# A change to a kernel

A Trainium2 kernel in Tile for eight cores. Each change is traced through the code before it is run; then its result is given, and at the end why.

## The inputs

From the reference program:

~~~python
kernel_name = 'mk_prb_d1_jaxref_r4_d640e3'
~~~

The reference program's inputs, by name, type and shape, before any split over the cores:

~~~text
L0_attn_hidden_states: bfloat16 [16, 512, 256]
L0_attn_up_w: bfloat16 [512, 256]
L0_attn_gate_w: bfloat16 [512, 256]
L0_attn_conv_w: bfloat16 [512, 4]
L0_attn_conv_b: bfloat16 [512]
L0_attn_q_w: bfloat16 [64, 512]
L0_attn_k_w: bfloat16 [64, 512]
L0_attn_g_w: bfloat16 [64, 512]
L0_attn_g_b: bfloat16 [64]
L0_attn_tau_w: bfloat16 [64, 512]
L0_attn_tau_b: bfloat16 [64]
L0_attn_ig_w1: bfloat16 [16, 512]
L0_attn_ig_w2: bfloat16 [512, 16]
L0_attn_ig_b2: bfloat16 [512]
L0_attn_residual_weight: bfloat16 [512]
L0_attn_norm_weight: bfloat16 [512]
L0_attn_down_w: bfloat16 [256, 512]
L0_ffn_w1_w: bfloat16 [1024, 256]
L0_ffn_w1_s: bfloat16 [1024]
L0_ffn_w2_w: bfloat16 [1024, 256]
L0_ffn_w2_s: bfloat16 [1024]
L0_ffn_h1_w: bfloat16 [1024, 1024]
L0_ffn_h1_s: bfloat16 [1024]
L0_ffn_h2_w: bfloat16 [1024, 1024]
L0_ffn_h2_s: bfloat16 [1024]
L0_ffn_w3_w: bfloat16 [256, 1024]
L0_ffn_w3_s: bfloat16 [256]
~~~

## The kernel

This version passes the check below.

~~~python
import numpy as np
from concourse import mybir
from concourse.bass import AP
from concourse.masks import make_identity
from concourse.libnrt import PhysicalAddress, get_dma_mask_from_physical, logical_to_physical_core_id
BF = mybir.dt.bfloat16
F = mybir.dt.float32
U8 = mybir.dt.uint8
AF = mybir.ActivationFunctionType
OP = mybir.AluOpType
ALL8 = ("core_a", "core_b", "hbm")
def input_shard_spec():
    return {
        "L0_attn_hidden_states": (ALL8, None, None),
        "L0_ffn_w1_w": (ALL8, None),
        "L0_ffn_w2_w": (ALL8, None),
        "L0_ffn_h1_w": (ALL8, None),
        "L0_ffn_h2_w": (ALL8, None),
        "L0_ffn_w3_w": (None, ALL8),
    }
NARM = 512
LEVELS_FINE = (16, 8, 4, 2, 1)
def _masks():
    m = np.zeros((128, 6, 32), np.uint8)
    j = np.arange(32)[:, None]
    i = np.arange(32)[None, :]
    for n, h in enumerate(LEVELS_FINE):
        ok = (j // (2 * h) == i // (2 * h)) & (j % (2 * h) < h) & (i % (2 * h) >= h)
        m[:, n, :] = np.tile(ok, (4, 1))
    m[:, 5, :] = np.tile(j == i, (4, 1))
    return m
def kernel(tc, ins, outs):
    nc = tc.nc
    V, G, S, T = nc.vector, nc.gpsimd, nc.scalar, nc.tensor
    A = lambda n: ins["L0_attn_" + n]
    W = lambda n: ins["L0_ffn_" + n]
    import contextlib
    with contextlib.ExitStack() as es:
        p = es.enter_context(tc.sbuf_pool(name="main", bufs=1))
        wk = es.enter_context(tc.sbuf_pool(name="work", bufs=2))
        pp = es.enter_context(tc.psum_pool(name="psum", bufs=1))
        def mm():
            return pp.tile([128, 512], F, tag="mm", bufs=6, name="mm")
        def tp(shape, dt):
            return pp.tile(shape, dt, tag="tp", bufs=2, name="tp")
        EN = mybir.EngineType
        es.enter_context(tc.manual_schedule(engines={EN.Activation, EN.DVE, EN.PE, EN.Pool, EN.SP}))
        ident = p.tile([128, 128], BF, name="ident")
        x_sb = p.tile([128, 8, 256], BF, name="x_sb")
        xv = A("hidden_states").rearrange("b (t p) d -> p b t d", p=128)
        w12 = p.tile([128, 2, 256], BF, name="w12")
        qkgt = p.tile([128, 2, 512], BF, name="qkgt", tag="sh2")
        upw = p.tile([128, 4, 256], BF, name="upw", tag="sh0")
        ig1w = p.tile([16, 512], BF, name="ig1w")
        ig2w = p.tile([128, 4, 16], BF, name="ig2w")
        s3row = p.tile([128, 256], BF, name="s3row")
        cwb = p.tile([128, 4, 4], BF, name="cwb")
        msk = p.tile([128, 6, 32], U8, name="msk")
        NA, NB = 20, 30
        vrowA = p.tile([NA, 128], BF, name="vrowA")
        vrowB = p.tile([NB, 128], BF, name="vrowB")
        off, vsrc = {}, {}
        for vrow, grp in ((vrowA, (("cb", A("conv_b"), 4), ("s1", W("w1_s"), 8), ("s2", W("w2_s"), 8))),
                          (vrowB, (("sh1", W("h1_s"), 8), ("sh2", W("h2_s"), 8), ("igb", A("ig_b2"), 4),
                                   ("rw", A("residual_weight"), 4), ("nw", A("norm_weight"), 4)))):
            r0 = 0
            for nm, src, n in grp:
                off[nm] = (vrow is vrowB, r0)
                vsrc[nm] = (vrow[r0:r0 + n, :], src.rearrange("(t p) -> t p", p=128))
                r0 += n
        for nm in ("g_b", "tau_b"):
            off[nm] = (True, r0)
            vsrc[nm] = (vrowB[r0:r0 + 1, :].rearrange("o (b k) -> o b k", b=2), A(nm).rearrange("(o b k) -> o b k", o=1, b=1).to_broadcast([1, 2, 64]))
            r0 += 1
        col = lambda nm, i=0: vecs[off[nm][0]][:, off[nm][1] + i:off[nm][1] + i + 1]
        Q, Q2 = nc.sync.dma_start, nc.scalar.dma_start
        Q3 = nc.gpsimd.dma_start
        QT = nc.sync.dma_start_transpose
        Q(out=x_sb[:, 0:2, :], in_=xv[:, 0, 0:2])
        Q2(out=x_sb[:, 2:4, :], in_=xv[:, 0, 2:4])
        make_identity(nc, ident[:])
        Q(out=w12[:, 0], in_=W("w1_w")[:, :])
        Q2(out=w12[:, 1], in_=W("w2_w")[:, :])
        Q(out=upw[:], in_=A("up_w").rearrange("(t p) i -> p t i", p=128))
        Q(out=x_sb[:, 4:8, :], in_=xv[:, 1])
        for k in ("s1", "s2", "cb"):
            Q3(out=vsrc[k][0], in_=vsrc[k][1])
        Q(out=cwb[:], in_=A("conv_w").rearrange("(t p) w -> p t w", p=128))
        for n, nm in enumerate(("q_w", "k_w", "g_w", "tau_w")):
            Q(out=qkgt[64 * (n % 2):64 * (n % 2) + 64, n // 2, :], in_=A(nm)[:, :])
        for k in ("sh1", "sh2", "igb", "rw", "nw", "g_b", "tau_b"):
            Q(out=vsrc[k][0], in_=vsrc[k][1])
        Q(out=s3row[:], in_=W("w3_s").rearrange("(o n) -> o n", o=1).to_broadcast([128, 256]))
        Q(out=ig1w[:], in_=A("ig_w1")[:, :])
        Q(out=ig2w[:], in_=A("ig_w2").rearrange("(t p) r -> p t r", p=128))
        Q(out=msk[:], in_=nc.inline_tensor(_masks(), name="level_masks_c")[:, :, :])
        epsc = p.tile([128, 1], F, name="epsc")
        zeros = p.tile([128, 512], BF, name="zeros", tag="ksq")
        V.memset(zeros[:], 0.0)
        V.memset(epsc[:], 1e-5)
        S.preload_act_table_set("abs_reciprocal_sqrt_and_small")
        mhalf = p.tile([128, 8], F, name="mhalf")
        V.memset(mhalf[:], -0.5)
        lnc = p.tile([128, 1], F, name="lnc")
        V.memset(lnc[:], float(8 * np.log(2.0)))
        ones1 = p.tile([128, 2], BF, name="ones1")
        V.memset(ones1[:], 1.0)
        onesf = p.tile([128, 1], F, name="onesf")
        V.memset(onesf[:], 1.0)
        xT = p.tile([128, 4, 2, 516], BF, name="xT", tag="r2")
        V.memset(xT[:, :, :, 0:4], 0.0)
        ones_bd = p.tile([128, 128], BF, name="ones_bd")
        V.memset(ones_bd[:], 0.0)
        V.memset(ones_bd[0:64, 0:64], 1.0)
        V.memset(ones_bd[64:128, 64:128], 1.0)
        igA = p.tile([128, 4, 32], BF, name="igA")
        V.memset(igA[:], 0.0)
        igB = p.tile([128, 4, 4, 32], BF, name="igB")
        V.memset(igB[:], 0.0)
        fd = p.tile([128, 2, 4, 32], BF, name="fd")
        AT = p.tile([128, 2, 4, 512], BF, name="AT")
        st = p.tile([128, 8, 6], F, name="st")
        mv = p.tile([128, 8, 2], F, name="mv")
        rstd = p.tile([128, 8], F, name="rstd")
        xn = p.tile([128, 8, 256], BF, name="xn", tag="sh8")
        xnT = p.tile([128, 2, 1024], BF, name="xnT")
        mA = p.tile([128, 2, 2, 128], BF, name="mA")
        mB = p.tile([128, 8, 128], BF, name="mB", tag="sh6")
        mC = p.tile([128, 10, 128], BF, name="mC", tag="sh7")
        eA = p.tile([128, 2, 8, 2, 128], BF, name="eA", tag="r1")
        eB = p.tile([128, 8, 8, 128], BF, name="eB", tag="r0")
        eC = p.tile([128, 8, 10, 128], BF, name="eC")
        shT = p.tile([128, 4, 2, 512], BF, name="shT")
        sg = p.tile([128, 4, 2, 512], BF, name="sg")
        hA = p.tile([128, 8, 1024], BF, name="hA")
        hB = p.tile([128, 8, 1024], BF, name="hB")
        vecs = [p.tile([128, NA], F, name="vecA"), p.tile([128, NB], F, name="vecB")]
        cw = p.tile([128, 4, 4], F, name="cw")
        gbh = p.tile([128, 5], F, name="gbh")
        def warm(n):
            ps = mm()
            for _ in range(n):
                T.matmul(ps[:], lhsT=zeros[:, 0:128], rhs=zeros[:], start=True, stop=True)
        def stat(*tiles):
            for t in tiles:
                V.bn_stats(st[:, t, :], x_sb[:, t, :])
            for t in tiles:
                V.bn_aggr(mv[:, t, :], st[:, t, :])
        def rstd_of(t0, t1):
            sl = slice(t0, t1)
            if t0 < 4:
                S.activation(rstd[:, sl], mv[:, sl, 1], AF.Abs_reciprocal_sqrt, bias=epsc[:, 0:1])
            else:
                V.tensor_scalar(rstd[:, sl], mv[:, sl, 1], 1e-5, None, op0=OP.add)
                G.tensor_tensor(rstd[:, sl], rstd[:, sl], mhalf[:, sl], op=OP.pow)
        def vec_of(i, vrow, n):
            ps = tp([128, n], BF)
            T.transpose(ps[:], vrow[:], ident[0:n, 0:n])
            V.tensor_copy(vecs[i][:], ps[:])
        def normed(b):
            for t in range(4 * b, 4 * b + 4):
                V.tensor_scalar(xn[:, t, :], x_sb[:, t, :], mv[:, t, 0:1], rstd[:, t:t + 1], op0=OP.subtract, op1=OP.mult)
        def xnT_of(b, evac):
            pss = [tp([128, 4, 128], BF) for _ in range(2)]
            for t in range(4):
                for kt in range(2):
                    T.transpose(pss[kt][:, t, :], xn[:, 4 * b + t, kt * 128:kt * 128 + 128], ident[:])
            for kt, e in enumerate(evac):
                e(xnT[:, kt, 512 * b:512 * b + 512], pss[kt][:].rearrange("p t c -> p (t c)"))
        def up(t, b, ev):
            ps = mm()
            for kt in range(2):
                T.matmul(ps[:], lhsT=upT[:, kt, t * 128:t * 128 + 128], rhs=xnT[:, kt, b * 512:b * 512 + 512], start=kt == 0, stop=kt == 1)
            ev(xT[:, t, b, 4:516], ps[:])
        def gate(t, b):
            ps = mm()
            for kt in range(2):
                T.matmul(ps[:], lhsT=gateT[:, kt, t * 128:t * 128 + 128], rhs=xnT[:, kt, b * 512:b * 512 + 512], start=kt == 0, stop=kt == 1)
            th = p.tile([128, 512], F, name="th", tag=f"th{(t + b) % 2}")
            S.activation(th[:], ps[:], AF.Tanh, scale=0.5)
            V.scalar_tensor_tensor(sg[:, t, b, :], th[:], 1.0, ps[:], op0=OP.add, op1=OP.mult)
        cvs = {}
        def conv(t, E, b0=0, b1=2, last=None):
            if t not in cvs:
                cvs[t] = wk.tile([128, 2, 512], BF, name=f"c0_{t}", bufs=1)
            c0 = cvs[t][:, b0:b1]
            if E is G:
                E.tensor_scalar(c0, xT[:, t, b0:b1, 1:513], cw[:, t, 0:1], col("cb", t), op0=OP.mult, op1=OP.add)
            else:
                S.activation(c0, xT[:, t, b0:b1, 1:513], AF.Identity, bias=col("cb", t), scale=cw[:, t, 0:1])
            yield
            c1 = None
            for j in range(1, 4):
                if c1 is None or (j == 3 and last):
                    E = last if j == 3 and last else E
                    c1 = p.tile([128, b1 - b0, 512], BF, name="c1", tag="th0" if E is V else "th1")
                E.tensor_scalar(c1[:], xT[:, t, b0:b1, 1 + j:513 + j], cw[:, t, j:j + 1], 0.0, op0=OP.mult, op1=OP.add)
                yield
                E.tensor_tensor(c0, c0, c1[:], op=OP.add)
                yield
        def conv_silu(t):
            S.activation(shT[:, t], cvs[t][:], AF.Silu)
        def l1_mm(b, m):
            pa, pb = mm(), mm()
            for w, ps in ((0, pa), (1, pb)):
                for kt in range(2):
                    T.matmul(ps[:], lhsT=eA[:, w, m, kt, :], rhs=xnT[:, kt, b * 512:b * 512 + 512], start=kt == 0, stop=kt == 1)
            return b, m, pa, pb
        def l1_out(b, m, pa, pb):
            sil = wk.tile([128, 512], BF, name="sil", bufs=3)
            S.activation(sil[:], pa[:], AF.Silu, scale=col("s1", m))
            V.scalar_tensor_tensor(hA[:, m, b * 512:b * 512 + 512], pb[:], col("s2", m), sil[:], op0=OP.mult, op1=OP.mult)
        def l1(b, m):
            l1_out(*l1_mm(b, m))
        def take(gen, n):
            for _ in range(n):
                if next(gen, 0) == 0:
                    return
        def shares(*pairs):
            with tc.collective(replica_groups=[list(range(8))], shared_outs=[e[:] for e, _ in pairs], sems=len(pairs)) as cc:
                for sem, (e, m) in zip(cc.sems, pairs):
                    n = cc.remote_dma_broadcast_einops(e[:], m[:], remote_sem=sem, repeat="R p f g -> S p R f g")
                    cc.wait_inc(sem, n, acquire=[e[:]])
        warm(6)
        pss = [tp([128, 2, 128], BF) for _ in range(2)]
        for n in range(4):
            T.transpose(pss[n // 2][:, n % 2, :], w12[:, n // 2, (n % 2) * 128:(n % 2) * 128 + 128], ident[:])
        stat(0, 1)
        rstd_of(0, 2)
        stat(2, 3)
        for n in range(2):
            S.copy(mA[:, n], pss[n][:])
        shares((eA[:, 0], mA[:, 0]), (eA[:, 1], mA[:, 1]))
        G.memset(fd[:], 0.0)
        for b in range(2):
            base = AT[:, b, 0, 0:128]
            (ps_, pn_), (is_, in_) = base.ap
            G.memset(AP(base.tensor, base.offset, [(ps_, pn_), (640, 4), (is_, in_)]), 0.0)
        QT(mB[:], W("h1_w")[:, :])
        QT(mC[:, 0:8], W("h2_w")[:, :])
        QT(mC[:, 8:10].rearrange("p (o a) c -> p o (a c)", o=1), W("w3_w")[:, :])
        wT = p.tile([128, 2, 512], BF, name="wT")
        for a in range(2):
            QT(wT[:, a].rearrange("p (c f) -> p c f", f=128), qkgt[:, a, :])
        rstd_of(2, 4)
        upT = p.tile([128, 2, 512], BF, name="upT")
        for a, copy in ((0, S.copy), (1, V.tensor_copy)):
            ps = pp.tile([128, 4, 128], BF, tag="mm", bufs=6, name="mm")
            for c_i in range(4):
                T.transpose(ps[:, c_i, :], upw[:, c_i, a * 128:a * 128 + 128], ident[:])
            if a:
                normed(0)
            copy(upT[:, a], ps[:].rearrange("p c d -> p (c d)"))
        xnT_of(0, (V.tensor_copy, S.copy))
        stat(4, 5, 6, 7)
        rstd_of(4, 8)
        up(2, 0, S.copy)
        up(0, 0, S.copy)
        up(1, 0, S.copy)
        up(3, 0, V.tensor_copy)
        S.preload_act_table_set("silu_and_others")
        vec_of(0, vrowA, NA)
        V.tensor_copy(cw[:], cwb[:])
        normed(1)
        l1(0, 0)
        second = l1_mm(0, 1)
        xnT_of(1, (V.tensor_copy, V.tensor_copy))
        third = l1_mm(0, 2)
        l1_out(*second)
        cA0, cA1, cB, cC = conv(2, G, 0, 1), conv(2, G, 1, 2), conv(0, V), conv(1, V)
        cD, cE = conv(3, G, 1, 2), conv(3, V, 0, 1, last=G)
        take(cA0, 7)
        up(2, 1, V.tensor_copy)
        up(0, 1, S.copy)
        take(cA1, 4)
        l1_out(*third)
        take(cB, 1)
        up(1, 1, S.copy)
        up(3, 1, S.copy)
        take(cB, 2)
        l1(0, 3)
        take(cB, 1)
        V.tensor_mul(mC[:, 8:10].rearrange("p a c -> p (a c)"), mC[:, 8:10].rearrange("p a c -> p (a c)"), s3row[:])
        shares((eB, mB), (eC, mC))
        gateT = p.tile([128, 2, 512], BF, name="gateT")
        downR = p.tile([128, 4, 256], BF, name="downR", tag="sh5")
        QT(gateT[:], A("gate_w")[:, :])
        QT(downR[:], A("down_w")[:, :])
        take(cA1, 3)
        l1(0, 4)
        take(cB, 1)
        l1(0, 5)
        take(cB, 1)
        take(cC, 1)
        l1(0, 6)
        take(cB, 1)
        l1(0, 7)
        take(cC, 1)
        take(cD, 7)
        for m in range(8):
            l1(1, m)
            if m < 5:
                take(cC, 1)
            if m == 1:
                conv_silu(0)
            if m == 2:
                V.tensor_copy(igB[:, :, :, 0:16], ig2w[:].unsqueeze(2).to_broadcast([128, 4, 4, 16]))
            if m == 4:
                ps = tp([128, 4, 16], BF)
                for c_i in range(4):
                    T.transpose(ps[:, c_i, :], ig1w[:, c_i * 128:c_i * 128 + 128], ident[0:16, 0:16])
                S.copy(igA[:, :, 0:16], ps[:])
                take(cE, 1)
            if m in (5, 6):
                take(cE, 2)
            if m == 6:
                take(cE, 2)
            if m == 5:
                conv_silu(1)
            if m == 6:
                ig2T = p.tile([128, 512], BF, name="ig2T", tag="mA")
                ps = tp([128, 4, 128], BF)
                for c_i in range(4):
                    T.transpose(ps[:, c_i, :], igB[:, c_i].rearrange("p g r -> p (g r)"), ident[:])
                S.copy(ig2T[:], ps[:].rearrange("p c d -> p (c d)"))
                vec_of(1, vrowB, NB)
        V.tensor_scalar(gbh[:, 0:1], col("tau_b"), 0.5, None, op0=OP.mult)
        V.tensor_scalar(gbh[:, 1:5], vecs[1][:, off["igb"][1]:off["igb"][1] + 4], 0.5, None, op0=OP.mult)
        conv_silu(2)
        conv_silu(3)
        S.preload_act_table(AF.Gelu)
        hC = hA
        outb = p.tile([128, 8, 256], BF, name="outb", tag="sh8")
        acc = p.tile([128, 8, 256], F, name="acc")
        queue = []
        def hidden_group(src, dst, e, snm, m, t0, t1):
            def mms(alloc=mm):
                ps = alloc()
                for k in range(8):
                    T.matmul(ps[:, 0:t1 - t0], lhsT=e[:, m, k, :], rhs=src[:, k, t0:t1], start=k == 0, stop=k == 7)
                return ps
            return mms, lambda ps: S.activation(dst[:, m, t0:t1], ps[:, 0:t1 - t0], AF.Gelu, scale=col(snm, m))
        def final_group(tt):
            def mms():
                ps = mm()
                for k in range(8):
                    T.matmul(ps[:, 0:256], lhsT=hC[:, k, tt * 128:tt * 128 + 128], rhs=eC[:, k, 8:10, :].rearrange("p a c -> p (a c)"), start=k == 0, stop=k == 7)
                return ps
            return mms, lambda ps: V.tensor_add(outb[:, tt, :], ps[:, 0:256], acc[:, tt, :])
        def last_group(tt):
            def mms():
                pss = [mm() for _ in range(2)]
                for c_i, ks in ((0, range(7)), (1, range(3)), (0, (7,)), (1, range(3, 8))):
                    for k in ks:
                        T.matmul(pss[c_i][:, 0:128], lhsT=hC[:, k, tt * 128:tt * 128 + 128], rhs=eC[:, k, 8 + c_i, :], start=k == 0, stop=k == 7)
                return pss
            def ev(pss):
                for c_i, ps in enumerate(pss):
                    sl = slice(128 * c_i, 128 * c_i + 128)
                    V.tensor_add(outb[:, tt, sl], ps[:, 0:128], acc[:, tt, sl])
            return mms, ev
        early = [p.tile([128, 8, 2, 256], BF, name=f"early{i}", tag=f"r{1 + i}") for i in range(2)]
        late = p.tile([128, 8, 4, 256], BF, name="late", tag="r0")
        ov = outs[0].rearrange("(r b) (t p) d -> p r b t d", p=128, b=2)
        ccs = []
        ring = [list(range(8))]
        def stores(src, t0):
            for n in range(src.shape[2]):
                tt = t0 + n
                nc.sync.dma_start(out=ov[:, :, tt // 4, tt % 4, :], in_=src[:, :, n, :])
        def send_early(i):
            if not ccs:
                ccs.append(es.enter_context(contextlib.ExitStack()))
                ccs.append(ccs[0].enter_context(tc.collective(replica_groups=ring, shared_outs=[e[:] for e in early], sems=2)))
            cc, dst = ccs[1], early[i][:]
            n = cc.remote_dma_broadcast_einops(dst, outb[:, 2 * i:2 * i + 2, :], remote_sem=cc.sems[i], repeat="R p f g -> S p R f g")
            cc.wait_inc(cc.sems[i], n, acquire=[dst])
            if i == 1:
                ccs[0].close()
            stores(dst, 2 * i)
        def open_late():
            ccs.append(es.enter_context(tc.collective(replica_groups=ring, shared_outs=[late[:]], sems=5)))
        def to_root(cc, arrived, dst, src, last):
            for arm in tc.SwitchCoreId([EN.Pool], n=NARM):
                first = arm.logical - arm.logical % 8
                cores = [logical_to_physical_core_id(first + r, arm.node_id_4) for r in range(8)]
                masks = [get_dma_mask_from_physical(c, cores[0]) for c in cores]
                r = arm.logical % 8
                root = PhysicalAddress.from_phys(cores[0])
                if r or not last:
                    cc.remote_dma(dst[:, r], src, remote_sem=arrived[last * r // 4], local_sem=cc.sems[4], pid=root.pnc, routing_id=root.rid, dma_engine_mask=masks[r])
                if last:
                    cc.wait_inc(cc.sems[4], (3 if r else 2) * masks[r].bit_count(), acquire_for_writing=[outb[:, 4:8, :]])
                if r == 0:
                    for n, (r0, r1) in enumerate(((1, 4), (4, 8)) if last else ((0, 8),)):
                        cc.wait_inc(arrived[n], sum(m.bit_count() for m in masks[r0:r1]), acquire=[dst[:, r0:r1]])
        def send_late(i, t0, t1):
            cc = ccs[2]
            to_root(cc, cc.sems[i:4], late[:, :, t0 - 4:t1 - 4, :], outb[:, t0:t1, :], int(i == 2))
        def root_stores():
            for arm in tc.SwitchCoreId([EN.SP], n=NARM):
                if arm.logical % 8 == 0:
                    stores(late[:, :, 0:3], 4)
                    nc.sync.dma_start(out=ov[:, 0, 1, 3, :], in_=outb[:, 7, :])
                    for r0, r1 in ((1, 4), (4, 8)):
                        nc.sync.dma_start(out=ov[:, r0:r1, 1, 3, :], in_=late[:, r0:r1, 3, :])
        def sender(group, fn, *a):
            mms, ev = group
            def ev2(ps):
                ev(ps)
                fn(*a)
            return mms, ev2
        def h1g(b, m):
            return hidden_group(hA, hB, eB, "sh1", m, 512 * b, 512 * b + 512)
        def h2g(m, t0, t1):
            return hidden_group(hB, hC, eC, "sh2", m, t0, t1)
        queue += [h1g(0, m) for m in range(8)] + [h1g(1, m) for m in range(4)] + [h2g(m, 0, 512) for m in range(8)]
        queue += [h1g(1, m) for m in range(4, 8)]
        queue += [final_group(0), sender(final_group(1), send_early, 0), final_group(2), sender(final_group(3), send_early, 1)]
        queue += [h2g(m, 512, 768) for m in range(8)] + [h2g(0, 768, 896)]
        queue += [final_group(4), sender(final_group(5), send_late, 0, 4, 6)]
        queue += [h2g(m, 768, 896) for m in range(1, 8)] + [h2g(0, 896, 1024)]
        queue += [sender(final_group(6), send_late, 1, 6, 7)]
        queue += [h2g(m, 896, 1024) for m in range(1, 8)]
        queue += [sender(last_group(7), send_late, 2, 7, 8)]
        held = []
        def ffn(n=1, hold=False, **how):
            for _ in range(min(n, len(queue))):
                mms, ev = queue.pop(0)
                ps = mms(**how)
                held.append((ev, ps))
                if not hold:
                    release()
        def release():
            while held:
                ev, ps = held.pop(0)
                ev(ps)
        vtok = p.tile([128, 8, 512], BF, name="vtok")
        vT = p.tile([128, 4, 2, 512], BF, name="vT", tag="vx")
        z = wk.tile([128, 512], BF, name="z")
        def z_all():
            ps = tp([128, 512], F)
            for kt in range(4):
                for j in range(4):
                    T.matmul(ps[32 * j:32 * j + 32, :], lhsT=igA[:, kt, :], rhs=xT[:, kt, j // 2, 4:516], start=kt == 0, stop=kt == 3, tile_position=(0, 32 * j))
            V.tensor_copy(z[:], ps[:])
        def value(*pair):
            banks = [mm() for _ in range(4)]
            for j in range(4):
                sl = slice(32 * j, 32 * j + 32)
                T.matmul(banks[j][:], lhsT=ig2T[sl, pair[j % 2] * 128:pair[j % 2] * 128 + 128], rhs=z[sl, :], start=True, stop=True, tile_position=(32 * j, 0))
            for j, i in ((0, 0), (2, 0), (1, 1), (3, 1)):
                t, b = pair[i], j // 2
                th = p.tile([128, 512], F, name="th", tag=f"th{b}")
                S.activation(th[:], banks[j][:], AF.Tanh, bias=gbh[:, 1 + t:2 + t], scale=0.5)
                V.scalar_tensor_tensor(vT[:, t, b, :], th[:], 1.0, xT[:, t, b, 4:516], op0=OP.add, op1=OP.mult)
            for t in pair:
                vtok_of(t)
        def vtok_of(t):
            for b in range(2):
                QT(vtok[:, 4 * b:4 * b + 4, t * 128:t * 128 + 128], vT[:, t, b, :])
        tau = p.tile([128, 512], F, name="tau", tag="sh0")
        u = p.tile([128, 512], F, name="u", tag="sh1")
        g = p.tile([128, 512], F, name="g", tag="sh3")
        lg = p.tile([128, 512], F, name="lg", tag="sh6")
        gt = p.tile([128, 512], F, name="gt", tag="sh4")
        c = p.tile([128, 512], F, name="c", tag="sh2")
        kf = p.tile([128, 512], F, name="kf", tag="sh7")
        nn = p.tile([128, 512], F, name="nn")
        ksq = p.tile([128, 512], BF, name="ksq", tag="ksq")
        qs = p.tile([128, 512], BF, name="qs")
        kn = p.tile([128, 512], BF, name="kn")
        def proj(n):
            ps = mm()
            for kt in (0, 1, 3, 2):
                for b in range(2):
                    T.matmul(ps[64 * b:64 * b + 64, :], lhsT=wT[:, n // 2, kt * 128 + (n % 2) * 64:kt * 128 + (n % 2) * 64 + 64],
                             rhs=shT[:, kt, b, :], start=kt == 0, stop=kt == 2)
            return ps
        ffn(3, hold=True)
        pk = proj(1)
        pt = proj(3)
        release()
        V.tensor_copy(kf[:], pk[:])
        S.square(ksq[:], pk[:])
        S.activation(tau[:], pt[:], AF.Tanh, bias=gbh[:, 0:1], scale=0.5)
        S.preload_act_table(AF.Softplus)
        pg = proj(2)
        S.activation(g[:], pg[:], AF.Softplus, bias=col("g_b"))
        S.preload_act_table_set("natural_log_exp_and_others")
        pn = tp([128, 512], F)
        T.matmul(pn[:], lhsT=ones_bd[:], rhs=ksq[:], start=True, stop=True)
        pq = proj(0)
        V.tensor_scalar(tau[:], tau[:], 0.5, 0.5, op0=OP.mult, op1=OP.add)
        V.tensor_scalar(nn[:], pn[:], 1e-24, None, op0=OP.max)
        z_all()
        V.tensor_scalar(qs[:], pq[:], 0.5 * 64 ** -0.5, None, op0=OP.mult)
        V.tensor_mul(gt[:], g[:], tau[:])
        V.tensor_tensor_scan(c[:], onesf[:].to_broadcast([128, 512]), gt[:], 0.0, op0=OP.mult, op1=OP.add)
        V.tensor_scalar(lg[:], g[:], 2.0 ** -63, None, op0=OP.max)
        nref = p.tile([128, 3], F, name="nref")
        cr = c[:].rearrange("p (n w) -> p n w", w=128)
        V.tensor_scalar(nref[:], cr[:, 0:3, 127], -1.0, None, op0=OP.mult)
        V.tensor_scalar(u[:], pg[:], col("g_b"), None, op0=OP.add)
        S.activation(nn[:], nn[:], AF.Ln, scale=65536.0)
        S.activation(lg[:], lg[:], AF.Ln)
        ffn(6, hold=True)
        ffn(1, hold=True, alloc=lambda: tp([128, 512], F))
        V.tensor_tensor(lg[:], lg[:], u[:], op=OP.min)
        V.tensor_mul(lg[:], lg[:], tau[:])
        V.scalar_tensor_tensor(lg[:], nn[:], -0.5, lg[:], op0=OP.mult, op1=OP.add)
        FINE = (64, 32, 16, 8, 4, 2, 1)
        X = {}
        xt_ = p.tile([128, 2, 512], BF, name="x_big")
        X[256], X[128] = xt_[:, 0], xt_[:, 1]
        dd, dpair, xpair = {}, {}, {}
        for i in range(0, 7, 2):
            n = min(2, 7 - i)
            dt_ = wk.tile([128, n, 512], mybir.dt.float16, name=f"d{i}", tag=f"c0_{i // 2}", bufs=1)
            xt_ = p.tile([128, n, 512], BF, name=f"x{i}", **({"tag": ("upT", None, "x2", None, "wT")[i]} if i < 6 else {}))
            for k in range(n):
                dd[FINE[i + k]], X[FINE[i + k]] = dt_[:, k], xt_[:, k]
            dpair[i], xpair[i] = dt_, xt_
        def split(a, h):
            return a.rearrange("p (n two h) -> p n two h", two=2, h=h)
        def diff(h, E):
            cv, dv = split(c[:], h), split(dd[h], h)
            ref = cv[:, :, 0, h - 1:h].to_broadcast([128, 256 // h, h])
            E.tensor_tensor(dv[:, :, 0, :], cv[:, :, 0, :], ref, op=OP.subtract)
            E.tensor_tensor(dv[:, :, 1, :], ref, cv[:, :, 1, :], op=OP.subtract)
        for h in (16, 8, 4, 2, 1):
            diff(h, G)
        for h in (64, 32):
            diff(h, V)
        pos = lambda h, n, r: (X[h][:, 2 * h * n:2 * h * n + h], X[h][:, 2 * h * n + h:2 * h * n + 2 * h], nref[:, r:r + 1], cr[:, r, 127:128])
        for h, n, r in ((256, 0, 1), (128, 0, 0), (128, 1, 2)):
            k_, q_, nr, rf = pos(h, n, r)
            o = 2 * h * n
            S.activation(k_, c[:, o:o + h], AF.Exp, bias=nr)
            S.activation(q_, c[:, o + h:o + 2 * h], AF.Exp, bias=rf, scale=-1.0)
        S.activation(lg[:], lg[:], AF.Exp, bias=lnc[:, 0:1])
        V.tensor_mul(kn[:], kf[:], lg[:])
        S.activation(xpair[2][:], dpair[2][:], AF.Exp)
        S.activation(xpair[0][:], dpair[0][:], AF.Exp)
        S.activation(xpair[4][:], dpair[4][:], AF.Exp)
        S.activation(xpair[6][:], dpair[6][:], AF.Exp)
        S.preload_act_table(AF.Gelu)
        def scale_x(h, E=V):
            xv_ = split(X[h], h)
            E.tensor_mul(xv_[:, :, 0, :], xv_[:, :, 0, :], split(kn[:], h)[:, :, 0, :])
            E.tensor_mul(xv_[:, :, 1, :], xv_[:, :, 1, :], split(qs[:], h)[:, :, 1, :])
        def lv():
            return [mm() for _ in range(2)]
        def score256():
            ps = lv()
            x_ = X[256]
            for J in range(2):
                for b in range(2):
                    T.matmul(ps[b][:, J * 256:J * 256 + 256], lhsT=x_[64 * b:64 * b + 64, J * 128:J * 128 + 128], rhs=x_[64 * b:64 * b + 64, 256:512], start=True, stop=True)
            for b in range(2):
                V.tensor_copy(AT[:, b, 0:2, 256:512], ps[b][:].rearrange("p (j i) -> p j i", j=2))
        def score128():
            ps = lv()
            x_ = X[128]
            for n in range(2):
                for b in range(2):
                    T.matmul(ps[b][:, n * 128:n * 128 + 128], lhsT=x_[64 * b:64 * b + 64, n * 256:n * 256 + 128],
                             rhs=x_[64 * b:64 * b + 64, n * 256 + 128:n * 256 + 256], start=True, stop=True)
            for b in range(2):
                base = AT[:, b, 0, 128:256]
                (ps_, pn_), (is_, in_) = base.ap
                V.tensor_copy(AP(base.tensor, base.offset, [(ps_, pn_), (1280, 2), (is_, in_)]), ps[b][:, 0:256].rearrange("p (j i) -> p j i", j=2))
        def dview(p0, p1, c0, w, b):
            base = AT[p0:p1, b, 0, c0:c0 + w]
            (ps_, pn_), (is_, in_) = base.ap
            return AP(base.tensor, base.offset, [(ps_, pn_), (640, 4), (is_, in_)])
        def fine(ps, o, L, R):
            for n in range(16):
                for b in range(2):
                    sl = slice(64 * b, 64 * b + 64)
                    po = 32 * (n % 4)
                    T.matmul(ps[b][po:po + 32, o + (n // 4) * 32:o + (n // 4) * 32 + 32], lhsT=L[sl, n * 32:n * 32 + 32],
                             rhs=R[sl, n * 32:n * 32 + 32], start=True, stop=True, tile_position=(64 * b, po))
        def fine_out(ps, o, n):
            for b in range(2):
                V.copy_predicated(fd[:, b], msk[:, n:n + 1, :].to_broadcast([128, 4, 32]),
                                  ps[b][:, o:o + 128].rearrange("p (j i) -> p j i", j=4))
        def score_mid():
            ps = lv()
            for n in range(4):
                for b in range(2):
                    sl = slice(64 * b, 64 * b + 64)
                    T.matmul(ps[b][0:64, n * 64:n * 64 + 64], lhsT=X[64][sl, n * 128:n * 128 + 64], rhs=X[64][sl, n * 128 + 64:n * 128 + 128], start=True, stop=True)
            for n in range(8):
                for b in range(2):
                    sl = slice(64 * b, 64 * b + 64)
                    po = 64 * (n % 2)
                    T.matmul(ps[b][po:po + 32, 256 + (n // 2) * 32:256 + (n // 2) * 32 + 32], lhsT=X[32][sl, n * 64:n * 64 + 32],
                             rhs=X[32][sl, n * 64 + 32:n * 64 + 64], start=True, stop=True, tile_position=(64 * b, po))
            fine(ps, 384, X[16], X[16])
            for b in range(2):
                copy = (V.tensor_copy, S.copy)[b]
                copy(dview(0, 64, 64, 64, b), ps[b][0:64, 0:256].rearrange("p (j i) -> p j i", j=4))
                for gq in range(2):
                    copy(dview(64 * gq, 64 * gq + 32, 64 * gq + 32, 32, b), ps[b][64 * gq:64 * gq + 32, 256:384].rearrange("p (j i) -> p j i", j=4))
            fine_out(ps, 384, 0)
        def score_fine():
            ps = lv()
            for n, h in enumerate((8, 4, 2, 1)):
                fine(ps, 128 * n, X[h], X[h])
            for n in range(4):
                fine_out(ps, 128 * n, n + 1)
        def score_diag():
            ps = lv()
            fine(ps, 0, kn, qs)
            fine_out(ps, 0, 5)
            for gq in range(4):
                for b in range(2):
                    V.tensor_copy(dview(32 * gq, 32 * gq + 32, 32 * gq, 32, b), fd[32 * gq:32 * gq + 32, b])
        xg = p.tile([128, 4, 2, 512], BF, name="xg", tag="vx")
        rms = p.tile([128, 8], F, name="rms")
        downT = p.tile([128, 4, 256], BF, name="downT", tag="nn")
        xsqs = {}
        def down_weights():
            for c_i in range(4):
                V.tensor_scalar(downT[:, c_i, :], downR[:, c_i, :], col("nw", c_i), None, op0=OP.mult)
        def attend(b, t):
            ps = mm()
            for J in range(4):
                T.matmul(ps[:, J * 128:512], lhsT=vtok[:, 4 * b + J, t * 128:t * 128 + 128], rhs=AT[:, b, J, J * 128:512], start=J == 0, stop=J == 3)
            og = wk.tile([128, 512], BF, name="og")
            V.scalar_tensor_tensor(og[:], shT[:, t, b, :], col("rw", t), ps[:], op0=OP.mult, op1=OP.add)
            V.tensor_mul(xg[:, t, b, :], og[:], sg[:, t, b, :])
            xsqs[b, t] = wk.tile([128, 512], BF, name=f"xsq{t}", bufs=1)
            V.tensor_mul(xsqs[b, t][:], xg[:, t, b, :], xg[:, t, b, :])
        def rms_of(b):
            ps = tp([128, 4], F)
            for tt in range(4):
                for t in range(4):
                    T.matmul(ps[:, tt:tt + 1], lhsT=xsqs[b, t][:, tt * 128:tt * 128 + 128], rhs=ones1[:, 0:1], start=t == 0, stop=t == 3)
            sl = slice(4 * b, 4 * b + 4)
            V.tensor_scalar(rms[:, sl], ps[:], 1.0 / 512, 4e-5, op0=OP.mult, op1=OP.add)
            G.tensor_tensor(rms[:, sl], rms[:, sl], mhalf[:, 0:4], op=OP.pow)
        def down(b, tt):
            ps = tp([128, 256], F)
            for t in range(4):
                T.matmul(ps[:], lhsT=xg[:, t, b, tt * 128:tt * 128 + 128], rhs=downT[:, t, :], start=t == 0, stop=t == 3)
            i = 4 * b + tt
            V.scalar_tensor_tensor(acc[:, i, :], ps[:], rms[:, i:i + 1], x_sb[:, i, :], op0=OP.mult, op1=OP.add)
        scale_x(256)
        scale_x(128)
        release()
        score256()
        score128()
        for h in (64, 32, 16):
            scale_x(h)
        ffn()
        value(0, 1)
        ffn()
        score_mid()
        ffn()
        for h in (8, 4, 2, 1):
            scale_x(h, G)
        value(2, 3)
        ffn()
        score_fine()
        ffn()
        score_diag()
        gate(0, 0)
        ffn()
        gate(1, 0)
        ffn()
        attend(0, 0)
        gate(2, 0)
        ffn()
        attend(0, 1)
        gate(3, 0)
        down_weights()
        ffn()
        attend(0, 2)
        attend(0, 3)
        ffn()
        gate(0, 1)
        ffn(2)
        rms_of(0)
        ffn(2)
        for tt in range(4):
            down(0, tt)
            if tt == 1:
                ffn()
        ffn()
        for t in range(4):
            attend(1, t)
            if t < 3:
                gate(t + 1, 1)
            ffn()
        ffn(2)
        rms_of(1)
        open_late()
        ffn()
        for tt in range(4):
            down(1, tt)
            ffn()
        ffn(99)
        root_stores()
~~~

## The check

Each version is built for the chip and then run in the instruction-level simulator with its race detector on. The run must end, and the outputs must be finite and agree with the reference within bounds. A version can fail by a data race, a semaphore race, a deadlock, NaN or inf, wrong values, a read of memory that it has not written, or a refusal by the build. The simulator fills memory that was never written with NaN and refuses most reads of bytes that still belong to an earlier tile. Tile gives a tile its slot at its first write; tiles of one tag take their slots in the order in which the code first writes them, while other ready work may be reordered; a deadlock over slots is found when the kernel is built.

## Change 1, to the kernel above

~~~diff
--- before.py
+++ after.py
@@ -650,6 +650,7 @@
         scale_x(256)
         scale_x(128)
         release()
+        ffn()
         score256()
         score128()
         for h in (64, 32, 16):
@@ -681,7 +682,7 @@
         attend(0, 3)
         ffn()
         gate(0, 1)
-        ffn(2)
+        ffn()
         rms_of(0)
         ffn(2)
         for tt in range(4):
~~~

### Trace

1. The diff, in order.
   - Hunk 1 adds `ffn()` after `release()` and before `score256()`. It takes one queue entry, allocates one "mm" PSUM tile, and adds eight matmuls and one Gelu.
   - Hunk 2 turns `ffn(2)` after `gate(0, 1)` into `ffn()`, so one entry fewer is taken there. No shape, tag, semaphore or DMA text changes.

2. Which entry does each call take? Pops before hunk 1: `ffn(3, hold=True)`, `ffn(6, hold=True)`, `ffn(1, hold=True, alloc=...)`, which is 10, entries 0 to 9. The queue is h1g(0,0..7) at 0-7, h1g(1,0..3) at 8-11, h2g(0..7, 0, 512) at 12-19, h1g(1,4..7) at 20-23, and `final_group(0)` at 24. The added call takes entry 10, h1g(1,2).

3. Running count from there, new version: 11 after hunk 1, then 12 before `value(0, 1)`, 13 after it, 14 after score_mid, 15 after `value(2, 3)`, 16 after score_fine, 17 after `gate(0, 0)`, 18, 19, 20 through `down_weights()`, 21 after `attend(0, 3)`, 22 after `gate(0, 1)`. The old version reached 20 after `attend(0, 3)` and 22 after its `ffn(2)`. The counts agree from `rms_of(0)` onward.

4. Does any final group now read `acc` before `down` writes it? `ffn(2)` after `rms_of(0)` brings 24, so entry 24 is popped inside the down loop at `tt == 1`, after down(0,0) wrote acc[:,0]. Entries 25 and later follow `down(0, 3)`. The shifted window covers entries 10 to 21 only, all hidden groups, which read no `acc`.

5. Operands of entry 10: `hidden_group(hA, hB, eB, "sh1", 2, 512, 1024)`. hA columns 512:1024 were written by `l1(1, m)` for m = 0..7; eB comes from `shares((eB, mB), (eC, mC))`; the scale `col("sh1", 2)` lies in vecs[1], written by `vec_of(1, vrowB, NB)`. All stand earlier in the code, and entry 8 already read the same columns. The output hB[:,2,512:1024] is read only by the h2g entries over columns from 512 up.

6. `hC = hA`: does an earlier h2g overwrite hA too soon? Entry 12 now comes after `value(0, 1)` and writes hA[:,0,0:512]. Readers of columns 0:512 are entries 0 to 7, all issued before it; entries 8 to 11 and 20 to 23 read columns 512:1024. Queue order itself is unchanged, and Tile tracks the write-after-read. No overlap appears.

7. Can the extra mm tile deadlock? Tag "mm" has 6 slots. `ffn(6, hold=True)` fills six, with the seventh held group in "tp". `release()` then issues seven Gelus on ScalarE, ahead of the added matmuls in program order. The added tile needs the oldest held slot, whose reader is the first of those Gelus. That Gelu waits only on its own finished matmuls and earlier ScalarE work (the Exps and the preload). Nothing there waits on a later PE instruction, so the slot comes free.

8. Slots after that: `score256()` takes two, `score128()` takes two, the next `ffn()` takes one; then `value(0, 1)` takes four banks, likely the added tile's, the two of score256, and one of score128. Their readers, `V.tensor_copy` out of ps[b] and the added Gelu, are all coded before. Later the score functions take two banks, gate and attend one each, and each is evacuated by statements before the next allocation. "tp" gains no tile.

9. Bank conflict? The Trainium skill's PSUM page says that different row tiles of one tiling mode writing one bank and quadrant at the same time collide. The shifted order still gives `fine` its separate ps[0] and ps[1], and `value` four banks for its four row tiles. A new tenant waits for the former reader, so matmuls of two tenants do not overlap.

10. ScalarE table: the added Gelu follows `S.preload_act_table(AF.Gelu)` and the held Gelus, so no switch precedes it. VectorE and Pool receive nothing new.

11. Aliased late buffers: `late` shares tag r0 with eB. Entries 20 to 23, the last readers of eB, are popped by the `ffn(2)` after `rms_of(0)`, long before `open_late()`. The `send_early` positions are unmoved, so the collectives keep their order against `early` on r1 and r2.

12. Weighing: no fault was reached. The riskiest new access is the added group's mm tile directly after six held ones, closed by `release()` in the line above it. The forecast is a pass.

Verdict before the run: it passes the check (chance of passing: 95 in 100).

### Result

The version passed the check.

## Why change 1 passed

A near version read memory that it had not written, or went out of bounds:

~~~text
concourse.bass_interp.WorkerFailure: Worker process crashed during simulation: 1 (exit code 1), 2 (exit code 1), 3 (exit code 1), 4 (exit code 1), 5 (exit code 1), 6 (exit code 1), 7 (exit code 1), 8 (exit code 1)
Worker 1 raised RuntimeError: Attempt to read data for sbuf tensor acc_556 (id: 82) accessed memory that's uninitialized
(The other workers' errors are in this exception's `raised`, and on stderr.)
~~~

From that version to this one:

~~~diff
--- before.py
+++ after.py
@@ -683,5 +683,5 @@
         ffn()
         gate(0, 1)
-        ffn(2)
+        ffn()
         rms_of(0)
         ffn(2)
~~~

The place that could most easily have broken is the first read of `acc`. Queue entry 24, `final_group(0)`, ends in `V.tensor_add(outb[:, tt, :], ps[:, 0:256], acc[:, tt, :])`, and acc[:, 0] is first written by `down(0, 0)`. Code order decides, since `ffn` issues a group's evacuation where it is called.

With the added `ffn()`, 21 entries are popped after `attend(0, 3)`. The shortened call after `gate(0, 1)` makes 22, and `ffn(2)` after `rms_of(0)` makes 24, that is entries 0 to 23. `final_group(0)` therefore falls to `if tt == 1: ffn()`, after `down(0, 0)` and `down(0, 1)`.

The near version differs in one line: it keeps `ffn(2)` after `gate(0, 1)`. That makes 23, and the following `ffn(2)` makes 25, so entry 24 reads acc before any `down`. Its message, a read of `sbuf tensor acc_556` that is "uninitialized", fits exactly that read; it names the tensor but not the instruction, and the count leaves no other candidate, since every other read of `acc` still follows the `down` that writes it.

The rule comes from the code's own counts. The added mm tile is safe because `release()` stands directly above it.

On a chip. No chip run of this version is shown, and a pass in the simulator leaves that open.

The trace in hindsight. The forecast was right. Steps 3 and 4 decided it: the running count puts `final_group(0)` at `tt == 1`, after `down(0, 0)`. One slip, in step 4: "The shifted window covers entries 10 to 21 only". Entries 10 to 20 move earlier, eleven of them; entry 21 is popped by the call after `gate(0, 1)` in both versions. The conclusion stands, since all of these are hidden groups. Step 11 is loose in the same way: of entries 20 to 23 only 22 and 23 are popped by the `ffn(2)` after `rms_of(0)`, entry 20 by the call after `attend(0, 3)` and entry 21 by the one after `gate(0, 1)`; all four still precede `open_late()`. The pass settles the slot question of steps 7 and 8 for the build, and the near version's message confirms that the `acc` order was the live risk. No step rested on left-out lines.

To carry over. When a call that pops a shared work queue is added or moved, recount the pops up to the first entry with a new operand, and check that the writer of that operand is still issued before it.
